# A change to a kernel

A Trainium2 kernel in raw Bass. Each change is traced through the code before it is run; then its result is given, and at the end why.

## The inputs

From the reference program:

~~~python
kernel_name = 'mk_conv_seq_d1_conv_nhwc192_e599f2'
_drawn_inputs = setup_inputs
def setup_inputs(seed: int = 0):
    np.random.seed(seed)
    _w = jnp.asarray
    def _rec_inputs():
        import jax
        import jax.numpy as jnp
        _gk = jax.random.key(seed)
        x = 7.572e-06 + 1 * jax.random.normal(jax.random.fold_in(_gk, 1), (16, 56, 56, 192), jnp.float32)
        return x
    x = _rec_inputs()
    def _L0_conv_setup():
        import jax, jax.numpy as jnp
        import numpy as np
        WS = 7
        SHIFT = 3
        NH = 6
        def layernorm(x, w, b, eps=1e-05):
            mu = jnp.mean(x, axis=-1, keepdims=True)
            var = jnp.var(x, axis=-1, keepdims=True)
            return (x - mu) * jax.lax.rsqrt(var + eps) * w + b
        key = jax.random.key(seed)
        ks = jax.random.split(key, 8)
        B, H, W, C = (16, 56, 56, 192)
        hid = 4 * C
        s = lambda k, shape, fan: jax.random.normal(k, shape, jnp.float32) * fan ** (-0.5)
        return {'x': jax.random.normal(ks[0], (B, H, W, C), jnp.float32), 'ln1_w': jnp.ones((C,), jnp.float32), 'ln1_b': jnp.zeros((C,), jnp.float32), 'qkv_w': s(ks[1], (C, 3 * C), C), 'qkv_b': jnp.zeros((3 * C,), jnp.float32), 'proj_w': s(ks[2], (C, C), C), 'proj_b': jnp.zeros((C,), jnp.float32), 'ln2_w': jnp.ones((C,), jnp.float32), 'ln2_b': jnp.zeros((C,), jnp.float32), 'mlp_w1': s(ks[3], (C, hid), C), 'mlp_b1': jnp.zeros((hid,), jnp.float32), 'mlp_w2': s(ks[4], (hid, C), hid), 'mlp_b2': jnp.zeros((C,), jnp.float32)}
    _L0_conv_all = _L0_conv_setup()
    _L0_conv_in = {k: v for k, v in _L0_conv_all.items() if k in ('ln1_w', 'ln1_b', 'qkv_w', 'qkv_b', 'proj_w', 'proj_b', 'ln2_w', 'ln2_b', 'mlp_w1', 'mlp_b1', 'mlp_w2', 'mlp_b2', )}
    del _L0_conv_all
    return {
        "x": x,
        "L0_conv_ln1_w": _L0_conv_in["ln1_w"],
        "L0_conv_ln1_b": _L0_conv_in["ln1_b"],
        "L0_conv_qkv_w": _L0_conv_in["qkv_w"],
        "L0_conv_qkv_b": _L0_conv_in["qkv_b"],
        "L0_conv_proj_w": _L0_conv_in["proj_w"],
        "L0_conv_proj_b": _L0_conv_in["proj_b"],
        "L0_conv_ln2_w": _L0_conv_in["ln2_w"],
        "L0_conv_ln2_b": _L0_conv_in["ln2_b"],
        "L0_conv_mlp_w1": _L0_conv_in["mlp_w1"],
        "L0_conv_mlp_b1": _L0_conv_in["mlp_b1"],
        "L0_conv_mlp_w2": _L0_conv_in["mlp_w2"],
        "L0_conv_mlp_b2": _L0_conv_in["mlp_b2"],
    }
def setup_inputs(seed=0):
    import zlib
    import numpy as np
    out = dict(_drawn_inputs(seed))
    spreads = {'L0_conv_ln1_w': (1.0, 0.2),
     'L0_conv_ln1_b': (0.0, 0.1),
     'L0_conv_qkv_b': (0.0, 0.1),
     'L0_conv_proj_b': (0.0, 0.1),
     'L0_conv_ln2_w': (1.0, 0.2),
     'L0_conv_ln2_b': (0.0, 0.1),
     'L0_conv_mlp_b1': (0.0, 0.1),
     'L0_conv_mlp_b2': (0.0, 0.1)}
    factors = {}
    for name, (base, spread) in spreads.items():
        noise = np.random.default_rng([zlib.crc32(name.encode()), seed]).standard_normal(out[name].shape)
        drawn = base * np.exp(spread * noise) if base else spread * noise
        out[name] = jnp.asarray(drawn.astype(out[name].dtype))
    for name, factor in factors.items():
        out[name] = (out[name] * factor).astype(out[name].dtype)
    return out
~~~

## The kernel

This version passes the check below. Parts that the changes do not touch are left out, as marked.

~~~python
from contextlib import ExitStack
import numpy as np
import concourse.bass as bass
from concourse import mybir
ALU = mybir.AluOpType
ACT = mybir.ActivationFunctionType
AX = mybir.AxisListType
F32 = mybir.dt.float32
F32R = mybir.dt.float32r
IMAGES, SIDE, C = 16, 56, 192
WS, SHIFT, HEADS = 7, 3, 6
HD = C // HEADS
TOK = WS * WS
ROWS_W = SIDE // WS
GROUPS = IMAGES * ROWS_W
WIN = ROWS_W
PAIRS = WIN // 2
WIDE = 64
EVEN = TOK + 1
N = WIN * EVEN
PAIR = WIDE + TOK
COLS = WIN * WIDE
M = WIN * TOK
BLOCKS = 4
PART = M // BLOCKS
HID = 4 * C
KC = HID // 128
A, B = 128, C - 128
# ... lines 29 to 34 stand in the diff
        def sb(name, shape, dt=F32):
            return ctx.enter_context(nc.sbuf_tensor(name, shape, dt))
        def sem(name):
            return ctx.enter_context(nc.semaphore(name))
        ident = sb("ident", [128, 128])
        raw_qkv = sb("raw_qkv", [128, 2, 3 * C])
        raw_proj = sb("raw_proj", [128, 2, C])
        raw_w1 = sb("raw_w1", [128, 2, HID])
        w2 = sb("w2", [128, KC, C])
        wqkv = sb("wqkv", [128, 4, 3 * C], F32R)
        wproj = sb("wproj", [128, 4, C], F32R)
        w1 = sb("w1", [128, 4, HID], F32R)
        lnw = sb("lnw", [128, 2, 2])
        lnb = sb("lnb", [128, 2, 2])
# ... lines 49 to 54 stand in the diff
        eps = sb("eps", [PART, BLOCKS])
        xin = sb("xin", [PART, 2, BLOCKS, C])
        xb = sb("xb", [PART, 2, BLOCKS, C])
        st1 = sb("st1", [PART, BLOCKS, 6])
        mv1 = sb("mv1", [PART, BLOCKS, 2])
        ve1 = sb("ve1", [PART, BLOCKS])
        rs1 = sb("rs1", [PART, BLOCKS])
        z1 = sb("z1", [PART, BLOCKS, C])
# ... lines 63 to 77 stand in the diff
        st2 = sb("st2", [PART, BLOCKS, 6])
        mv2 = sb("mv2", [PART, BLOCKS, 2])
        ve2 = sb("ve2", [PART, BLOCKS])
        rs2 = sb("rs2", [PART, BLOCKS])
        z2 = sb("z2", [PART, BLOCKS // 2, 2 * C])
        zh2 = sb("zh2", [128, 2, M], F32R)
        zl2 = sb("zl2", [128, M], F32R)
        g = sb("g", [128, KC, M])
        yT = sb("yT", [128, 2, M])
        yo = sb("yo", [PART, 2, BLOCKS, C])
# ... lines 88 to 104 stand in the diff
        ident_ready = sem("ident_ready")
        twice_ready = sem("twice_ready")
        w_hi = sem("w_hi")
# ... lines 108 to 114 stand in the diff
        stored = [sem("stored0"), sem("stored1")]
        bn1, mv1_done, ve1_done, rs1_done, z1_done = map(sem, ("bn1", "mv1_done", "ve1_done", "rs1_done", "z1_done"))
        bn2, mv2_done, ve2_done, rs2_done, z2_done = map(sem, ("bn2", "mv2_done", "ve2_done", "rs2_done", "z2_done"))
        t1_done, zh1_done, zl1_done = map(sem, ("t1_done", "zh1_done", "zl1_done"))
# ... lines 119 to 121 left out
        qk_ready = sem("qk_ready")
        v_done = sem("v_done")
        v_ready = sem("v_ready")
        s_done = sem("s_done")
        smax = sem("smax")
        s_sub = sem("s_sub")
        p_exp = sem("p_exp")
        p_sum = sem("p_sum")
        p_rcp = sem("p_rcp")
        p_norm = [sem("p_norm_pool"), sem("p_norm_dve")]
        pt_done = sem("pt_done")
        pt_ready = sem("pt_ready")
        pv_done = sem("pv_done")
        oh_ready = sem("oh_ready")
        ol_ready = sem("ol_ready")
# ... lines 137 to 140 left out
        g_done = sem("g_done")
# ... lines 142 to 144 left out
        yo_done = sem("yo_done")
        def wait(eng, s, per_group, group, k):
            v = group * per_group + k
            if not isinstance(v, int) or v > 0:
                eng.wait_ge(s, v)
        def span(p):
            return slice(PART * p, PART * (p + 1))
        def windows(cols, stride, n):
            return cols.rearrange("p (w t) -> p w t", t=stride)[:, :, 0:n]
        def in_windows(cols):
            return cols.rearrange("p (w t) -> p w t", t=WIDE)[:, :, 0:TOK]\
                       .rearrange("p w (r c) -> p w r c", c=WS)
        def in_rows(cols):
            return cols.rearrange("p (r w c) -> p w r c", r=WS, w=WIN)
        def blocks_of(cols, odd):
# ... lines 160 to 169 stand in the diff
            turn = (WS - SHIFT) * SIDE - SHIFT
            for lo, hi, src in ((0, turn, top + SHIFT), (turn, M - SHIFT, low), (M - SHIFT, M, top)):
                while lo < hi:
                    blk, at = divmod(lo, PART)
                    whole = 0 if at else (hi - lo) // PART
                    n, blocks = (PART, whole) if whole else (min(hi - lo, PART - at), 1)
                    yield at, n, slice(blk, blk + blocks), src * C, [[C, n], [PART * C, blocks], [1, C]]
                    lo += n * blocks
                    src = src + n * blocks
        def iterations(eng, body, last=GROUPS - 4):
            for i in range(3):
                body(i, i % 2)
            with eng.Fori(0, (last - 2) // 2) as j:
# ... lines 183 to 186 left out
        def attends(i):
            return not isinstance(i, int) or i < GROUPS
        def feeds(i):
            return not isinstance(i, int) or i > 0
        def more(i):
# ... lines 192 to 201 stand in the diff
            yield qk[:, :, A:C], w[:, 2 * A:2 * C].rearrange("p (a n) -> p a n", n=B)
            yield raw[:, 2 * C:3 * C], w[:, 2 * C:3 * C]
        QKV, PROJ_W, W1, W2 = range(4)
        LOADS = (4, 2, 4, 1)
        NLN1, NCONST = 7, 5 + KC
        Q0, K0, V0, QK1, V1, HID0 = range(6)
        block = ctx.enter_context(nc.Block())
        @block.sync
        def _(sp):
            def small(dst, v, lo, shape, loaded):
                sp.dma_start(dst, bass.AP(v.tensor, v.offset + lo, shape)).then_inc(loaded, 16)
            def load_norm(dst, v, loaded):
# ... lines 214 to 219 left out
            def load_weight(n, raw, w):
                sp.dma_start(raw[:, 0, :], w[0:A, :]).then_inc(weight_loaded[n], 16)
                cols = w.shape[1]
                sp.dma_start(raw[:, 1, :], bass.AP(w.tensor, w.offset + A * cols, [[0, 2], [cols, B], [1, cols]]))\
                  .then_inc(weight_loaded[n], 16)
# ... lines 225 to 242 left out
            sp.dma_start(w2[:, :, :], mlp_w2.rearrange("(k p) n -> p k n", p=128))\
              .then_inc(weight_loaded[W2], 16)
            def body(i, parity):
# ... lines 246 to 250 left out
                if feeds(i):
                    prev = i - 1
                    wait(sp, yo_done, 2, prev, 2)
# ... lines 254 to 260 left out
        def _(pool):
# ... lines 262 to 266 left out
            for n in range(2):
                pool.wait_ge(twice_ready, n + 1)
                pool.affine_select(out=twice[:, :], in_=twice[:, :], compare_op=ALU.not_equal, fill=1.0, base=-B * n,
                                   pattern=[[-1, B]], channel_multiplier=1).then_inc(twice_ready, 1)
            for t in (zh1[:, 0, :], zh1[:, 1, :], zl1[:, :]):
                pool.memset(t.bitcast(F32).rearrange("p (w t) -> p w t", t=WIDE)[:, :, TOK:WIDE], 0.0)
            pool.memset(qA[:, N:], 0.0)
# ... lines 274 to 287 stand in the diff
                wait(pool, used, 1, grp - 1, 1)
                pool.tensor_tensor(ve[:, :], mv[:, :, 1], eps[:, :], ALU.add).then_inc(ve_done, 1)
# ... lines 290 to 300 stand in the diff
                    if more(i + 1):
                        rstd(mv1, ve1, rs1, mv1_done, ve1_done, rs1_done, i + 2, z1_done)
                    rstd(mv2, ve2, rs2, mv2_done, ve2_done, rs2_done, i, z2_done)
            iterations(pool, body)
# ... lines 305 to 312 stand in the diff
                last.then_inc(bn, 1)
                wait(dve, bn, 1, grp, 1)
                dve.nop(nofuse=True)
                for p in range(BLOCKS):
                    last = dve.bn_aggr(mv[:, p, :], st[:, p, :])
                last.then_inc(mv_done, 1)
            def norm_apply(src, mv, rs, pieces, grp, mv_done, rs_done, z_done):
                wait(dve, rs_done, 1, grp, 1)
                wait(dve, mv_done, 1, grp, 1)
                for z, p, features in pieces:
                    last = dve.tensor_scalar(z, src[:, p, features], mv[:, p, 0:1], rs[:, p:p + 1],
                                             ALU.subtract, ALU.mult)
                last.then_inc(z_done, 1)
            def low_parts1(grp):
                wait(dve, zh1_done, 2, grp, 1)
                dve.tensor_tensor(in_windows(zl1[:, :]), in_rows(ps[:, T1, 0:M]), in_windows(zh1[:, 0, :]).bitcast(F32),
                                  ALU.subtract).then_inc(zl1_done, 1)
                wait(dve, zh1_done, 2, grp, 2)
                dve.tensor_tensor(in_windows(zh1[0:64, 1, :]), in_rows(ps[64:128, T1 + 1, 0:M]),
                                  in_windows(zh1[64:128, 1, :]).bitcast(F32), ALU.subtract).then_inc(zl1_done, 1)
            def low_parts2(grp):
                wait(dve, zh2_done, 3, grp, 1)
                dve.tensor_tensor(zl2[:, :], ps[:, T2, 0:M], zh2[:, 0, :].bitcast(F32), ALU.subtract)\
                   .then_inc(zl2_done, 1)
                for odd in range(2):
                    hi, lo = slice(64 * odd, 64 * odd + 64), slice(64 - 64 * odd, 128 - 64 * odd)
                    wait(dve, zh2_done, 3, grp, 2 + odd)
# ... lines 340 to 342 left out
            def stats1(grp, parity):
                wait(dve, x_loaded[parity], 16 * MOVES, grp // 2, 16 * MOVES)
                wait(dve, z1_done, 1, grp - 1, 1)
                norm_stats(xin[:, parity, :, :], st1, mv1, bn1, mv1_done, grp)
            def apply1(grp, parity):
                wait(dve, t1_done, 1, grp - 1, 1)
                pieces = [(z1[:, p, :], p, slice(0, C)) for p in range(BLOCKS)]
                norm_apply(xin[:, parity, :, :], mv1, rs1, pieces, grp, mv1_done, rs1_done, z1_done)
            def offset_bias(n, tiles):
# ... lines 352 to 354 left out
                last.then_inc(bias_ready, 1)
            def low_weight(n, pieces):
                dve.wait_ge(w_hi, n + 1)
                for lo, raw, hi, weight in pieces:
                    if weight is None:
                        last = dve.tensor_tensor(lo, raw, hi.bitcast(F32), ALU.subtract)
                    else:
                        last = dve.scalar_tensor_tensor(lo, raw, weight, hi.bitcast(F32), ALU.mult, ALU.subtract)
# ... lines 363 to 365 left out
            low_weight(QKV, [(lo, raw, hi, lnw[:, 0, part:part + 1]) for part in range(2)
                             for (raw, lo), (_, hi) in zip(qkv_pieces(raw_qkv[:, part, :], wqkv[:, 2 * part + 1, :]),
                                                           qkv_pieces(raw_qkv[:, part, :], wqkv[:, 2 * part, :]))])
            low_parts1(0)
            dve.wait_ge(ln1_loaded, 16 * NLN1)
            offset_bias(0, ((128, slice(Q0, QK1 + 1)), (B, slice(V1, V1 + 1))))
# ... lines 372 to 390 stand in the diff
                                  src[:, 2 * half:2 * half + 2, :], ALU.add).then_inc(add_done, 1)
            def result(prev, parity, half):
                if half == 0:
                    wait(dve, stored[parity], 16 * MOVES, prev // 2, 0)
# ... lines 395 to 413 stand in the diff
                    dve.wait_ge(consts_loaded, 16 * NCONST)
                    offset_bias(1, ((128, slice(HID0, HID0 + KC)),))
                if attends(i):
# ... lines 417 to 419 left out
                if more(i + 1) and attends(i):
                    stats1(i + 2, parity)
# ... lines 422 to 435 stand in the diff
                    wait(dve, xb_done, 1, i, 1)
                    wait(dve, yo_done, 2, i - 2, 2)
                    wait(dve, z2_done, 1, i - 1, 1)
                    for half in range(2):
                        wait(dve, proj_done, 2, i, half + 1)
                        residual(half, PROJ[half], xb[:, parity, :, :], x2[:, parity, :, :], x2_done)
                    wait(dve, x2_done, 2, i, 2)
                    norm_stats(x2[:, parity, :, :], st2, mv2, bn2, mv2_done, i)
                if feeds(i):
# ... lines 445 to 455 left out
        def _(act):
            def high_parts1(grp):
                wait(act, t1_done, 1, grp, 1)
                act.activation(in_windows(zh1[:, 0, :]), in_rows(ps[:, T1, 0:M]), ACT.Copy).then_inc(zh1_done, 1)
                act.activation(in_windows(zh1[64:128, 1, :]), in_rows(ps[64:128, T1 + 1, 0:M]), ACT.Copy)\
                   .then_inc(zh1_done, 1)
            def high_parts2(grp):
                wait(act, t2_done, 1, grp, 1)
                act.activation(zh2[:, 0, :], ps[:, T2, 0:M], ACT.Copy).then_inc(zh2_done, 1)
                for odd in range(2):
                    hi = slice(64 * odd, 64 * odd + 64)
# ... lines 467 to 499 stand in the diff
                act.activation(yT[:, part, :], ps[:, Y[part], 0:M], ACT.Identity, bias=b2[:, part:part + 1])\
                   .then_inc(yT_ready, 1)
            def high_weight(n, pieces):
                act.wait_ge(weight_loaded[n], 16 * LOADS[n])
                for hi, raw, weight in pieces:
                    last = act.activation(hi, raw, ACT.Copy, scale=weight)
                last.then_inc(w_hi, 1)
            def high_mlp_weights():
                high_weight(W1, [(w1[:, 2 * part, :], raw_w1[:, part, :], lnw[:, 1, part:part + 1]) for part in range(2)])
            high_weight(QKV, [(hi, raw, lnw[:, 0, part:part + 1]) for part in range(2)
# ... lines 510 to 516 stand in the diff
            act.wait_ge(pads_ready, 2)
            def body(i, parity):
                prev = i - 1
                if attends(i):
                    values(i)
                if feeds(i):
# ... lines 523 to 532 stand in the diff
                    act.activation(spare[:, :], ident[0:1, 0:1], ACT.Gelu).then_inc(spare_done, 1)
                    for m in range(KC):
                        wait(act, h_done, KC, prev, m + 1)
                        act.activation(g[:, m, :], ps[:, H[m], 0:M], ACT.Gelu, bias=biasf[:, HID0 + m:HID0 + m + 1])\
# ... lines 537 to 561 stand in the diff
                    high_mlp_weights()
                    act.wait_ge(bias_ready, 2)
                if more(i):
# ... lines 565 to 568 left out
        def _(pe):
            def transposes1():
                for p in range(BLOCKS):
                    for part in range(2):
# ... lines 573 to 575 left out
            def transposes2():
                for p in range(BLOCKS):
                    a0 = (C + B) * (p % 2)
                    pe.transpose(ps[:, T2, span(p)], z2[:, p // 2, a0:a0 + A], ident[0:PART, 0:PART])
                for h in range(BLOCKS // 2):
                    last = pe.transpose(ps[:, T2 + 1, span(h)], z2[:, h, A:A + 2 * B], ident[0:PART, 0:PART])
                last.then_inc(t2_done, 1)
            def offsets(n, raw, tiles):
                for col, p0, c0, m in tiles:
                    dst = ps[p0:p0 + m, OFFSETS[n], col:col + 1]
# ... lines 586 to 591 stand in the diff
                    act_, part = operands[n]
                    for s, per_group, group, k in waits.get(n, ()):
                        wait(pe, s, per_group, group, k)
                    if tokens is None:
                        last = pe.matmul(dst, cols(w, part), act_ if zh is zh2 else windows(act_, WIDE, EVEN),
                                         start=(n == 0), stop=(n == 4))
                    else:
                        last = pe.matmul(dst, act_[:, tokens], cols(w, part), start=(n == 0), stop=(n == 4))
                return last
            def qk(i, tiles):
# ... lines 602 to 610 stand in the diff
            def v(i):
                wait(pe, x2_done, 2, i - 1, 1)
                for p in range(PAIRS):
                    last = project(ps[0:PAIR + 1, V + p // 2, 256 * (p % 2):256 * (p % 2) + C], zh1, zl1, wqkv,
# ... lines 615 to 633 stand in the diff
                                   passes=passes, waits=waits)
# ... lines 635 to 642 stand in the diff
                for m in first:
                    chunk(m, (2,), {2: [(zl2_done, 2, prev, 1)]})
                for m in first:
                    chunk(m, (3, 4), {3: [(zh2_done, 3, prev, 3), (zl2_done, 2, prev, 2)]}).then_inc(h_done, 1)
                for m in range(len(first), KC):
                    chunk(m, range(5)).then_inc(h_done, 1)
            def mlp2_wide(prev):
                for k in range(KC):
                    wait(pe, g_done, KC, prev, k + 1)
                    last = pe.matmul(ps[:, Y[0], 0:M], w2[:, k, 0:A], g[:, k, :], start=(k == 0), stop=(k == KC - 1))
                last.then_inc(y_done, 1)
            def mlp2_narrow(prev):
                for k in range(KC):
                    half = slice(64 * (k % 2), 64 * (k % 2) + 64)
                    last = pe.matmul(ps[half, Y[1], 0:M], w2[:, k, A:C], g[:, k, :], start=(k < 2), stop=(k >= KC - 2))
                last.then_inc(y_done, 1)
            def turn_result(prev):
                wait(pe, yT_ready, 2, prev, 2)
                for p in range(BLOCKS):
                    bank, c0 = TY[p // 2], 256 * (p % 2)
                    pe.transpose(ps[0:PART, bank, c0:c0 + A], yT[:, 0, span(p)], ident[:, :])
                    last = pe.matmul(ps[0:PART, bank, c0 + A:c0 + C], yT[:, 1, span(p)], twice[:, :], start=True,
                                     stop=True)
# ... lines 666 to 701 stand in the diff
                        last.then_inc(proj_done, 1)
            pe.wait_ge(ident_ready, 2)
            wait(pe, z1_done, 1, 0, 1)
            transposes1()
            pe.wait_ge(weight_loaded[QKV], 16 * LOADS[QKV])
            pe.wait_ge(ln1_loaded, 16 * NLN1)
            offsets(0, raw_qkv, ((Q0, 0, 0, A), (K0, 0, C, A), (V0, 0, 2 * C, A), (QK1, 0, A, B),
                                 (QK1, B, C + A, B), (V1, 0, 2 * C + A, B)))
            pe.wait_ge(pads_ready, 1)
# ... lines 711 to 749 stand in the diff
                if feeds(i):
                    mlp2_narrow(prev)
                if more(i):
                    qk(i + 1, (2,))
                if attends(i):
                    proj(i)
                if feeds(i):
                    turn_result(prev)
                if more(i):
# ... lines 759 to 775 left out
~~~

## The check

Each version is built for the chip and then run in the instruction-level simulator with its race detector on. The run must end, and the outputs must be finite and agree with the reference within bounds. A version can fail by a data race, a semaphore race, a deadlock, NaN or inf, wrong values, a read of memory that it has not written, or a refusal by the build. The simulator fills memory that was never written with NaN and refuses most reads of bytes that still belong to an earlier tile. The race detector takes semaphore waits and drains, with what follows from them, as order. Queue order serves between TensorE's matmuls and transposes, except in the row-tile case below; on another engine it does not order a compute instruction's write after an earlier compute instruction's read, whatever the distance. It also counts as data races, when nothing orders them, two engines on one PSUM bank and 32-partition quadrant, reads included; two matmuls from different row tiles of one tiling mode into one bank and quadrant; and two Pool instructions in which different Q7 cores both read or both write the same 16 partitions, the cores being counted from each operand's start partition. A wait on an engine's compute instruction covers its earlier compute instructions. Most reads of SBUF or PSUM bytes last written under another tensor's name are refused, padding included.

## Change 1, to the kernel above

~~~diff
--- before.py
+++ after.py
@@ -29,6 +29,9 @@
 SCALE = float(HD) ** -0.5
 EPS = 1e-5
 MOVES = 5
+SLOTS = (0, 1, 2, 4, 3, 5)
+TILES = 2 * HEADS
+OUTER = 8
 def swin_kernel(nc, x, ln1_w, ln1_b, qkv_w, qkv_b, proj_w, proj_b, ln2_w, ln2_b, mlp_w1, mlp_b1, mlp_w2,
                 mlp_b2, out):
     with ExitStack() as ctx:
@@ -49,6 +52,7 @@
         bias = sb("bias", [128, 5 + KC])
         biasf = sb("biasf", [128, 5 + KC])
         projb = sb("projb", [PART, C])
+        projbv = sb("projbv", [PART, C])
         b2 = sb("b2", [128, 2])
         twice = sb("twice", [128, B])
         mhalf = sb("mhalf", [PART, BLOCKS])
@@ -63,15 +67,15 @@
         zh1 = sb("zh1", [128, 2, COLS], F32R)
         zl1 = sb("zl1", [128, COLS], F32R)
         qA = sb("qA", [128, N + WIDE - EVEN])
-        qB = sb("qB", [64, N + WIDE - EVEN])
-        kA = sb("kA", [128, WIN, 4, TOK])
-        kB = sb("kB", [64, WIN, 2, TOK])
-        vd = sb("vd", [128, PAIRS, 3, 2, 2, HD])
-        prob = sb("prob", [128, PAIRS, HEADS, 64])
-        mx = sb("mx", [128, PAIRS, HEADS])
-        psum_row = sb("psum_row", [128, PAIRS, HEADS])
-        rcp = sb("rcp", [128, PAIRS, HEADS])
-        pt = sb("pt", [128, PAIRS, 3, 2, TOK])
+        qB = sb("qB", [128, N + WIDE - EVEN])
+        kA = sb("kA", [128, N])
+        kB = sb("kB", [128, N])
+        vt = sb("vt", [PAIR + 1, PAIRS, C])
+        prob = sb("prob", [128, 2 * TILES, 64])
+        mx = sb("mx", [128, 2 * TILES])
+        psum_row = sb("psum_row", [128, 2 * TILES])
+        rcp = sb("rcp", [128, 2 * TILES])
+        pt = sb("pt", [128, 2 * TILES, TOK])
         oh = sb("oh", [128, 2, M], F32R)
         ol = sb("ol", [128, M], F32R)
         x2 = sb("x2", [PART, 2, BLOCKS, C])
@@ -88,17 +92,18 @@
         spare = sb("spare", [1, 1])
         ps = ctx.enter_context(nc.psum_tensor("ps", [128, 8, 512], F32))
         QK = (0, 1, 6)
-        V = 3
-        S = (5, 2, 0, 1)
+        V = 2
+        S = (4, 5, 0, 1, 0, 1)
         T2 = 6
-        H = (5, 2, 3, 4, 7, 6)
-        Y = (5, 2)
-        TY = (5, 2)
-        T1 = 3
-        TP = (0, 1, 7, 6)
-        PV = (0, 1)
-        PROJ = (3, 7)
-        OFFSETS = (5, 7)
+        H = (4, 5, 2, 3, 7, 6)
+        Y = (4, 5)
+        TY = (4, 5)
+        T1 = 0
+        TP = (2, 6)
+        PV = 0
+        PROJ = (2, 7)
+        OFFSETS = (4, 7)
+        PROJ_OFFSET = 7
         ln1_loaded = sem("ln1_loaded")
         consts_loaded = sem("consts_loaded")
         weight_loaded = [sem(f"{w}_loaded") for w in ("qkv", "proj", "w1", "w2")]
@@ -108,7 +113,8 @@
         w_lo = sem("w_lo")
         bias_mm = sem("bias_mm")
         bias_ready = sem("bias_ready")
-        zeroed = sem("zeroed")
+        projb_mm = sem("projb_mm")
+        projb_ready = sem("projb_ready")
         pads_ready = sem("pads_ready")
         eps_ready = sem("eps_ready")
         x_loaded = [sem("x_loaded0"), sem("x_loaded1")]
@@ -160,10 +166,12 @@
             return cols.rearrange("p (h e t) -> p h e t", e=2, t=PART)[:, :, odd, :]
         def stacked(cols):
             return cols.rearrange("p (h t) -> p h t", t=PART)
-        def half_rows(cols, half):
-            return cols.rearrange("p (r c) -> p r c", r=WS)[:, :, SIDE // 2 * half:SIDE // 2 * (half + 1)]
-        def outputs(half, part):
-            return ps[:, PV[half], part * M // 2:(part + 1) * M // 2].rearrange("p (r c) -> p r c", r=WS)
+        def by_window_parity(cols):
+            return cols.rearrange("p (u w c) -> p w u c", w=2, c=WS)
+        def outputs(part):
+            return ps[:, PV:PV + 2, part * M // 2:(part + 1) * M // 2].rearrange("p w (u c) -> p w u c", c=WS)
+        def half_of(t, half):
+            return t[:, TILES * half:TILES * (half + 1)]
         def moves(image_rows, win_row):
             top = (image_rows * SIDE + win_row * WS + SHIFT) * SIDE
             low = (image_rows * SIDE + ((win_row + 1) % ROWS_W) * WS) * SIDE
@@ -192,10 +200,9 @@
             return not isinstance(i, int) or i < GROUPS - 1
         def normalise(eng, i, half):
             wait(eng, p_rcp, 2, i, half + 1)
-            for p in (2 * half, 2 * half + 1):
-                eng.tensor_tensor(prob[:, p, :, 0:TOK], prob[:, p, :, 0:TOK],
-                                  rcp[:, p, :].unsqueeze(2).broadcast_to([128, HEADS, TOK]), ALU.mult)\
-                   .then_inc(p_norm[half], 1)
+            eng.tensor_tensor(half_of(prob, half)[:, :, 0:TOK], half_of(prob, half)[:, :, 0:TOK],
+                              half_of(rcp, half).unsqueeze(2).broadcast_to([128, TILES, TOK]), ALU.mult)\
+               .then_inc(p_norm[half], 1)
         def qkv_pieces(raw, w):
             qk = raw[:, 0:2 * C].rearrange("p (a n) -> p a n", n=C)
             yield qk[:, :, 0:A], w[:, 0:2 * A].rearrange("p (a n) -> p a n", n=A)
@@ -274,14 +281,13 @@
             pool.memset(qB[:, N:], 0.0).then_inc(pads_ready, 1)
             pool.memset(mhalf[:, :], -0.5)
             pool.memset(eps[:, :], EPS).then_inc(eps_ready, 1)
-            pool.memset(vd[:], 0.0)
-            pool.memset(prob[:, :, :, TOK:], 0.0).then_inc(pads_ready, 1)
+            pool.memset(prob[:, :, TOK:], 0.0).then_inc(pads_ready, 1)
             pool.wait_ge(eps_ready, 1)
             def add_proj_bias(grp, parity):
                 wait(pool, x_loaded[parity], 16 * MOVES, grp // 2, 16 * MOVES)
                 wait(pool, x2_done, 2, grp - 2, 2)
                 pool.tensor_tensor(xb[:, parity, :, :], xin[:, parity, :, :],
-                                   projb[:, :].unsqueeze(1).broadcast_to([PART, BLOCKS, C]), ALU.add)\
+                                   projbv[:, :].unsqueeze(1).broadcast_to([PART, BLOCKS, C]), ALU.add)\
                     .then_inc(xb_done, 1)
             def rstd(mv, ve, rs, mv_done, ve_done, rs_done, grp, used):
                 wait(pool, mv_done, 1, grp, 1)
@@ -290,11 +296,12 @@
                 wait(pool, ve_done, 1, grp, 1)
                 pool.tensor_tensor(rs[:, :], ve[:, :], mhalf[:, :], ALU.pow).then_inc(rs_done, 1)
             rstd(mv1, ve1, rs1, mv1_done, ve1_done, rs1_done, 0, z1_done)
-            pool.wait_ge(consts_loaded, 16 * NCONST)
+            pool.wait_ge(projb_ready, 1)
             add_proj_bias(0, 0)
             rstd(mv1, ve1, rs1, mv1_done, ve1_done, rs1_done, 1, z1_done)
             def body(i, parity):
                 if more(i):
+                    wait(pool, z2_done, 1, i - 1, 1)
                     add_proj_bias(i + 1, 1 - parity)
                 if attends(i):
                     normalise(pool, i, 0)
@@ -305,8 +312,6 @@
         @block.vector
         def _(dve):
             dve.memset(b2[B:128, 1:2], 0.0)
-            dve.memset(kA[:], 0.0)
-            dve.memset(kB[:], 0.0).then_inc(zeroed, 1)
             def norm_stats(src, st, mv, bn, mv_done, grp):
                 for p in range(BLOCKS):
                     last = dve.bn_stats(st[:, p, :], src[:, p, :])
@@ -372,19 +377,27 @@
             stats1(1, 1)
             low_weight(PROJ_W, [(wproj[:, 2 * part + 1, :], raw_proj[:, part, :], wproj[:, 2 * part, :], None)
                                 for part in range(2)])
+            dve.wait_ge(consts_loaded, 16 * NCONST)
+            dve.wait_ge(projb_mm, 1)
+            dve.tensor_tensor(projbv[:, :], ps[0:PART, PROJ_OFFSET, 0:C], projb[:, :], ALU.add).then_inc(projb_ready, 1)
             def low_mlp_weights():
                 low_weight(W1, [(w1[:, 2 * part + 1, :], raw_w1[:, part, :], w1[:, 2 * part, :], lnw[:, 1, part:part + 1])
                                 for part in range(2)])
-            def scores(i, pairs):
-                wait(dve, pt_done, PAIRS, i - 1, PAIRS)
-                for p in pairs:
-                    s = ps[:, S[p], 0:HEADS * TOK].rearrange("p (h k) -> p h k", k=TOK)
-                    wait(dve, s_done, PAIRS, i, p + 1)
-                    dve.tensor_reduce(mx[:, p, :], s, AX.X, ALU.max).then_inc(smax, 1)
-                    wait(dve, smax, PAIRS, i, p + 1)
-                    dve.tensor_tensor(prob[:, p, :, 0:TOK], s,
-                                      mx[:, p, :].unsqueeze(2).broadcast_to([128, HEADS, TOK]), ALU.subtract)\
-                       .then_inc(s_sub, 1)
+            def scores(i, part):
+                if part == 0:
+                    slots, src = slice(0, OUTER), ps[:, S[0]:S[1] + 1, 0:PAIRS * TOK]
+                    wait(dve, pt_done, 2, i - 1, 2)
+                else:
+                    slots, src = slice(OUTER, 2 * TILES), ps[:, S[2]:S[3] + 1, 0:2 * PAIRS * TOK]
+                wait(dve, s_done, 2, i, part + 1)
+                src = src.rearrange("p r (q k) -> p r q k", k=TOK)
+                peak, p = mx[:, slots], prob[:, slots, 0:TOK]
+                n = slots.stop - slots.start
+                dve.tensor_reduce(peak, src, AX.X, ALU.max).then_inc(smax, 1)
+                wait(dve, smax, 2, i, part + 1)
+                dve.tensor_tensor(p.rearrange("p (r q) k -> p r q k", r=2), src,
+                                  peak.rearrange("p (r q) -> p r q", r=2).unsqueeze(3)
+                                      .broadcast_to([128, 2, n // 2, TOK]), ALU.subtract).then_inc(s_sub, 1)
             def residual(half, bank, src, dst, add_done):
                 dve.tensor_tensor(dst[:, 2 * half:2 * half + 2, :],
                                   ps[0:PART, bank, :].rearrange("p (q n) -> p q n", n=256)[:, :, 0:C],
@@ -395,19 +408,18 @@
                 wait(dve, ty_done, 2, prev, half + 1)
                 residual(half, TY[half], x2[:, parity, :, :], yo[:, parity, :, :], yo_done)
             def row_sums(i, half):
-                wait(dve, p_exp, 2, i, half + 1)
-                pairs = slice(2 * half, 2 * half + 2)
-                dve.tensor_reduce(psum_row[:, pairs, :], prob[:, pairs, :, 0:TOK], AX.X, ALU.add).then_inc(p_sum, 1)
+                wait(dve, p_exp, 2, i, 2)
+                dve.tensor_reduce(half_of(psum_row, half), half_of(prob, half)[:, :, 0:TOK], AX.X, ALU.add)\
+                   .then_inc(p_sum, 1)
                 wait(dve, p_sum, 2, i, half + 1)
-                dve.reciprocal(rcp[:, pairs, :], psum_row[:, pairs, :]).then_inc(p_rcp, 1)
+                dve.reciprocal(half_of(rcp, half), half_of(psum_row, half)).then_inc(p_rcp, 1)
             def body(i, parity):
                 prev = i - 1
                 if attends(i):
-                    scores(i, (0, 1))
+                    scores(i, 0)
+                    scores(i, 1)
                 if feeds(i):
                     low_parts2(prev)
-                if attends(i):
-                    scores(i, (2, 3))
                 if more(i):
                     apply1(i + 1, 1 - parity)
                 if not feeds(i):
@@ -422,14 +434,11 @@
                 if more(i):
                     low_parts1(i + 1)
                 if attends(i):
-                    for half in range(2):
-                        wait(dve, oh_ready, 4, i, 2 * half + 2)
-                        dve.scalar_tensor_tensor(half_rows(ol[:, :], half), outputs(half, 0), biasf[:, V0:V0 + 1],
-                                                 half_rows(oh[:, 0, :], half).bitcast(F32), ALU.add, ALU.subtract)\
-                           .then_inc(ol_ready, 1)
-                        dve.scalar_tensor_tensor(half_rows(oh[64:128, 1, :], half), outputs(half, 1)[0:64],
-                                                 biasf[0:64, V1:V1 + 1], half_rows(oh[0:64, 1, :], half).bitcast(F32),
-                                                 ALU.add, ALU.subtract).then_inc(ol_ready, 1)
+                    wait(dve, oh_ready, 2, i, 2)
+                    dve.tensor_tensor(by_window_parity(ol[:, :]), outputs(0), by_window_parity(oh[:, 0, :]).bitcast(F32),
+                                      ALU.subtract).then_inc(ol_ready, 1)
+                    dve.tensor_tensor(by_window_parity(oh[64:128, 1, :]), outputs(1)[0:64],
+                                      by_window_parity(oh[0:64, 1, :]).bitcast(F32), ALU.subtract).then_inc(ol_ready, 1)
                 if not feeds(i):
                     low_mlp_weights()
                 if attends(i):
@@ -467,33 +476,22 @@
                     act.activation(blocks_of(zh2[hi, 1, :], odd), stacked(ps[hi, T2 + 1, 0:M // 2]), ACT.Copy)\
                        .then_inc(zh2_done, 1)
             def heads_45(grp):
-                wait(act, s_done, PAIRS, grp - 1, PAIRS)
+                wait(act, s_done, 2, grp - 1, 2)
                 wait(act, qk_done, 3, grp, 1)
-                for h in range(2):
-                    r, s = slice(32 * h, 32 * h + 32), slice(64 + 32 * h, 96 + 32 * h)
-                    act.activation(kB[r, :, h, :], windows(ps[s, QK[2], 0:N], EVEN, TOK), ACT.Identity,
-                                   bias=biasf[s, QK1:QK1 + 1])
-                act.activation(qB[:, 0:N], ps[0:64, QK[2], 0:N], ACT.Identity, bias=biasf[0:64, QK1:QK1 + 1])\
+                act.activation(kB[64:128, :], ps[64:128, QK[2], 0:N], ACT.Identity, bias=biasf[64:128, QK1:QK1 + 1])
+                act.activation(qB[64:128, 0:N], ps[0:64, QK[2], 0:N], ACT.Identity, bias=biasf[0:64, QK1:QK1 + 1])\
                    .then_inc(qk_ready, 1)
             def heads_0123(grp):
                 wait(act, qk_done, 3, grp, 2)
-                for h in range(4):
-                    r = slice(32 * h, 32 * h + 32)
-                    act.activation(kA[r, :, h, :], windows(ps[r, QK[1], 0:N], EVEN, TOK), ACT.Identity,
-                                   bias=biasf[r, K0:K0 + 1])
+                act.activation(kA[:, :], ps[:, QK[1], 0:N], ACT.Identity, bias=biasf[:, K0:K0 + 1])
                 wait(act, qk_done, 3, grp, 3)
                 act.activation(qA[:, 0:N], ps[:, QK[0], 0:N], ACT.Identity, bias=biasf[:, Q0:Q0 + 1])\
                    .then_inc(qk_ready, 1)
             def values(i):
                 wait(act, v_done, 1, i, 1)
-                wait(act, pv_done, 2, i - 1, 2)
-                vps = ps[:, V:V + 2, :].rearrange("p b (q n) -> p (b q) n", n=256)
-                for w in range(2):
-                    for par in range(2):
-                        src = vps[64 * w:64 * w + TOK, :, 0:C].rearrange("p q (j e d) -> p q j e d", j=3, e=2)
-                        last = act.activation(vd[64 * par:64 * par + TOK, :, :, w, par, :], src[:, :, :, par, :],
-                                              ACT.Copy)
-                last.then_inc(v_ready, 1)
+                wait(act, pv_done, 1, i - 1, 1)
+                act.activation(vt[:, :, :], ps[0:PAIR + 1, V:V + 2, :].rearrange("p b (q n) -> p (b q) n", n=256)[:, :, 0:C],
+                               ACT.Copy).then_inc(v_ready, 1)
             def feature_result(prev, part):
                 wait(act, y_done, 2, prev, part + 1)
                 wait(act, ty_done, 2, prev - 1, 2)
@@ -510,7 +508,6 @@
                               for raw, hi in qkv_pieces(raw_qkv[:, part, :], wqkv[:, 2 * part, :])])
             high_parts1(0)
             act.wait_ge(bias_ready, 1)
-            act.wait_ge(zeroed, 1)
             heads_45(0)
             heads_0123(0)
             high_weight(PROJ_W, [(wproj[:, 2 * part, :], raw_proj[:, part, :], 1.0) for part in range(2)])
@@ -523,10 +520,9 @@
                     wait(act, h_done, KC, prev - 1, KC)
                     high_parts2(prev)
                 if attends(i):
-                    for half in range(2):
-                        pairs = slice(2 * half, 2 * half + 2)
-                        wait(act, s_sub, PAIRS, i, 2 * half + 2)
-                        act.activation(prob[:, pairs, :, 0:TOK], prob[:, pairs, :, 0:TOK], ACT.Exp, scale=SCALE)\
+                    for part, slots in enumerate((slice(0, OUTER), slice(OUTER, 2 * TILES))):
+                        wait(act, s_sub, 2, i, part + 1)
+                        act.activation(prob[:, slots, 0:TOK], prob[:, slots, 0:TOK], ACT.Exp, scale=SCALE)\
                            .then_inc(p_exp, 1)
                 if feeds(i):
                     wait(act, spare_done, 2, prev - 1, 2)
@@ -537,25 +533,24 @@
                            .then_inc(g_done, 1)
                     wait(act, spare_done, 2, prev, 1)
                     act.activation(spare[:, :], ident[0:1, 0:1], ACT.Exp).then_inc(spare_done, 1)
-                    feature_result(prev, 0)
-                if attends(i):
-                    wait(act, pv_done, 2, i - 1, 2)
-                    for p in range(PAIRS):
-                        wait(act, pt_done, PAIRS, i, p + 1)
-                        act.activation(pt[:, p, :, :, :],
-                                       ps[:, TP[p], 0:384].rearrange("p (j w q) -> p j w q", j=3, w=2)[:, :, :, 0:TOK],
-                                       ACT.Copy).then_inc(pt_ready, 1)
                 if more(i):
                     wait(act, v_done, 1, i, 1)
                     high_parts1(i + 1)
+                if feeds(i):
+                    feature_result(prev, 0)
+                if attends(i):
+                    wait(act, pv_done, 1, i - 1, 1)
+                    for half in range(2):
+                        wait(act, pt_done, 2, i, half + 1)
+                        act.activation(half_of(pt, half).rearrange("p (r s) q -> p r s q", r=2),
+                                       ps[:, TP[half]:TP[half] + 2, 0:384]
+                                       .rearrange("p r (s t) -> p r s t", t=64)[:, :, :, 0:TOK],
+                                       ACT.Copy).then_inc(pt_ready, 1)
                 if attends(i):
                     wait(act, proj_done, 2, i - 1, 2)
-                    for half in range(2):
-                        wait(act, pv_done, 2, i, half + 1)
-                        act.activation(half_rows(oh[:, 0, :], half), outputs(half, 0), ACT.Identity,
-                                       bias=biasf[:, V0:V0 + 1]).then_inc(oh_ready, 1)
-                        act.activation(half_rows(oh[0:64, 1, :], half), outputs(half, 1)[0:64], ACT.Identity,
-                                       bias=biasf[0:64, V1:V1 + 1]).then_inc(oh_ready, 1)
+                    wait(act, pv_done, 1, i, 1)
+                    act.activation(by_window_parity(oh[:, 0, :]), outputs(0), ACT.Copy).then_inc(oh_ready, 1)
+                    act.activation(by_window_parity(oh[0:64, 1, :]), outputs(1)[0:64], ACT.Copy).then_inc(oh_ready, 1)
                 if feeds(i):
                     feature_result(prev, 1)
                 else:
@@ -586,6 +581,11 @@
                     pe.matmul(dst, raw[:, 0, c0:c0 + m], lnb[:, n, 0:1], start=True, stop=False)
                     last = pe.matmul(dst, raw[0:64, 1, c0:c0 + m], lnb[0:64, n, 1:2], start=False, stop=True)
                 last.then_inc(bias_mm, 1)
+            def proj_offset():
+                dst = ps[0:PART, PROJ_OFFSET, 0:C]
+                pe.matmul(dst, biasf[:, V0:V0 + 1].broadcast_to([A, PART]), raw_proj[:, 0, :], start=True, stop=False)
+                pe.matmul(dst, biasf[0:B, V1:V1 + 1].broadcast_to([B, PART]), raw_proj[0:B, 1, :], start=False, stop=True)\
+                  .then_inc(projb_mm, 1)
             def project(dst, zh, zl, w, cols, tokens=None, passes=range(5), waits={}):
                 operands = ((zh[:, 0, :], 0), (zh[:, 0, :], 1), (zl[:, :], 0), (zh[:, 1, :], 2), (zh[:, 1, :], 3))
                 for n in passes:
@@ -602,9 +602,9 @@
                 wait(pe, zh1_done, 2, i, 2)
                 wait(pe, zl1_done, 2, i, 2)
                 if tiles == (2,):
-                    wait(pe, pt_ready, PAIRS, i - 1, PAIRS)
+                    wait(pe, pt_ready, 2, i - 1, 2)
                 else:
-                    wait(pe, ol_ready, 4, i - 1, 4)
+                    wait(pe, ol_ready, 2, i - 1, 2)
                 for t in tiles:
                     project(ps[:, QK[t], 0:N], zh1, zl1, wqkv, lambda w, part: w[:, part, 128 * t:128 * t + 128])\
                         .then_inc(qk_done, 1)
@@ -615,19 +615,20 @@
                                    lambda w, part: w[:, part, 2 * C:3 * C],
                                    tokens=slice(2 * WIDE * p, 2 * WIDE * p + PAIR + 1))
                 last.then_inc(v_done, 1)
-            def s(i, pairs):
-                if 0 in pairs:
-                    wait(pe, qk_ready, 2, i, 2)
-                for lo, n, q, k in ((0, 4, qA, kA), (4, 2, qB, kB)):
-                    for p in pairs:
-                        if lo == 0 and p < 2:
-                            wait(pe, yo_done, 2, i - 2, p + 1)
+            def s(i):
+                wait(pe, qk_ready, 2, i, 2)
+                wait(pe, yo_done, 2, i - 2, 2)
+                for q, k, heads, row, col in ((qA, kA, (0, 1, 2, 3), 0, 0), (qB, kB, (4, 5), 64, PAIRS * TOK)):
+                    for half in range(2):
                         for w in range(2):
-                            c0, r = (2 * p + w) * EVEN, slice(64 * w, 64 * w + 64)
-                            last = pe.matmul(ps[r, S[p], lo * TOK:(lo + n) * TOK], q[:, c0:c0 + WIDE],
-                                             k[:, 2 * p + w, :, :].rearrange("p h k -> p (h k)"), start=True, stop=True)
-                        if lo:
-                            last.then_inc(s_done, 1)
+                            at = col + (2 * half + w) * TOK
+                            for e in range(2):
+                                c0 = (4 * half + 2 * e + w) * EVEN
+                                for n, h in enumerate(heads):
+                                    r = slice(row + 32 * n, row + 32 * n + 32)
+                                    last = pe.matmul(ps[64 * e:64 * e + 64, S[h], at:at + TOK], q[r, c0:c0 + WIDE],
+                                                     k[r, c0:c0 + TOK], start=True, stop=True)
+                    last.then_inc(s_done, 1)
             def mlp1(prev):
                 def chunk(m, passes, waits={}):
                     return project(ps[:, H[m], 0:M], zh2, zl2, w1, lambda w, part: w[:, part, 128 * m:128 * m + 128],
@@ -635,8 +636,8 @@
                 first = range(3)
                 wait(pe, zh2_done, 3, prev, 1)
                 for m in first:
-                    if m < 2 and attends(prev + 1):
-                        wait(pe, s_sub, PAIRS, prev + 1, m + 1)
+                    if m == 0 and attends(prev + 1):
+                        wait(pe, s_sub, 2, prev + 1, 1)
                     if m == 2 and attends(prev + 1):
                         wait(pe, v_ready, 1, prev + 1, 1)
                     chunk(m, (0, 1))
@@ -666,36 +667,42 @@
                     if p % 2:
                         last.then_inc(ty_done, 1)
             def turn_probs(i):
-                for p in range(PAIRS):
-                    wait(pe, p_norm[p // 2], 2, i, p % 2 + 1)
-                    if p >= 2:
-                        wait(pe, g_done, KC, i - 1, p + 3)
-                    for j in range(3):
-                        last = pe.transpose(ps[:, TP[p], 128 * j:128 * j + PAIR],
-                                            prob[0:PAIR, p, 2 * j:2 * j + 2, :].rearrange("p h k -> p (h k)"),
+                wait(pe, v_ready, 1, i, 1)
+                for half in range(2):
+                    wait(pe, p_norm[half], 1, i, 1)
+                    if feeds(i):
+                        wait(pe, g_done, KC, i - 1, 2 * half + 4)
+                    for n in range(TILES // 2):
+                        b = TILES // 2 * half + n
+                        last = pe.transpose(ps[:, TP[half] + n // 3, 128 * (n % 3):128 * (n % 3) + PAIR],
+                                            prob[0:PAIR, 2 * b:2 * b + 2, :].rearrange("p w k -> p (w k)"),
                                             ident[0:PAIR, 0:PAIR])
                     last.then_inc(pt_done, 1)
             def pv(i):
-                wait(pe, v_ready, 1, i, 1)
-                for p in range(PAIRS):
-                    wait(pe, pt_ready, PAIRS, i, p + 1)
-                    for w in range(2):
-                        for j in range(3):
-                            r = slice(64 * (j % 2), 64 * (j % 2) + 64)
-                            c0 = (2 * (p % 2) + w) * WS
-                            last = pe.matmul(outputs(p // 2, j // 2)[r, :, c0:c0 + WS],
-                                             vd[:, p, j, w, :, :].rearrange("p e d -> p (e d)"),
-                                             pt[:, p, j, w, :], start=True, stop=True)
-                    if p % 2:
-                        last.then_inc(pv_done, 1)
+                if more(i):
+                    wait(pe, zl1_done, 2, i + 1, 2)
+                for half in range(2):
+                    wait(pe, pt_ready, 2, i, half + 1)
+                    pe.nop(nofuse=True)
+                    for pp in range(2):
+                        for e in range(2):
+                            for n in range(3):
+                                slot = 3 * half + n
+                                h, b, p = SLOTS[slot], 2 * slot + pp, 2 * pp + e
+                                cols = slice(32 * (h % 4), 32 * (h % 4) + 32)
+                                for w in range(2):
+                                    r = slice(64 * w, 64 * w + TOK)
+                                    dst = ps[cols, PV + w, h // 4 * M // 2:(h // 4 + 1) * M // 2]\
+                                        .rearrange("p (r q c) -> p q r c", q=PAIRS, c=WS)[:, p]
+                                    last = pe.matmul(dst, vt[r, p, HD * h:HD * h + HD], pt[r, 2 * b + e, :], start=True,
+                                                     stop=True)
+                last.then_inc(pv_done, 1)
             def proj(i):
-                if more(i):
-                    wait(pe, zl1_done, 2, i + 1, 2)
                 if isinstance(i, int) and i == 0:
                     pe.wait_ge(w_lo, PROJ_W + 1)
-                wait(pe, oh_ready, 4, i, 3)
+                wait(pe, oh_ready, 2, i, 1)
                 for p in range(BLOCKS):
-                    waits = {} if p else {2: [(ol_ready, 4, i, 3)], 3: [(oh_ready, 4, i, 4), (ol_ready, 4, i, 4)]}
+                    waits = {} if p else {2: [(ol_ready, 2, i, 1)], 3: [(ol_ready, 2, i, 2)]}
                     last = project(ps[0:PART, PROJ[p // 2], 256 * (p % 2):256 * (p % 2) + C], oh, ol, wproj,
                                    lambda w, part: w[:, part, :], tokens=span(p), waits=waits)
                     if p % 2:
@@ -711,39 +718,38 @@
             pe.wait_ge(w_lo, QKV + 1)
             qk(0, (2,))
             qk(0, (1, 0))
+            pe.wait_ge(weight_loaded[PROJ_W], 16 * LOADS[PROJ_W])
+            pe.wait_ge(bias_ready, 1)
+            proj_offset()
             pe.wait_ge(pads_ready, 2)
             def body(i, parity):
                 prev = i - 1
                 if attends(i):
                     v(i)
-                    s(i, (0, 1))
+                    s(i)
                 if feeds(i):
                     wait(pe, z2_done, 1, prev, 1)
                     wait(pe, x2_done, 2, prev, 2)
                     if attends(i):
                         wait(pe, qk_ready, 2, i, 2)
                     transposes2()
-                if attends(i):
-                    s(i, (2, 3))
-                if feeds(i):
                     if isinstance(prev, int) and prev == 0:
                         pe.wait_ge(weight_loaded[W2], 16 * LOADS[W2])
                         pe.wait_ge(w_lo, W1 + 1)
                         pe.wait_ge(twice_ready, 3)
                     mlp1(prev)
-                    mlp2_wide(prev)
                 else:
                     pe.wait_ge(weight_loaded[W1], 16 * LOADS[W1])
                     pe.wait_ge(consts_loaded, 16 * NCONST)
+                    pe.wait_ge(projb_ready, 1)
                     offsets(1, raw_w1, [(HID0 + k, 0, 128 * k, 128) for k in range(KC)])
                     pe.wait_ge(bias_ready, 2)
                 if more(i):
                     wait(pe, z1_done, 1, i + 1, 1)
-                    if feeds(i):
-                        wait(pe, g_done, KC, prev, 4)
-                    else:
-                        wait(pe, v_ready, 1, i, 1)
+                    wait(pe, s_sub, 2, i, 2)
                     transposes1()
+                if feeds(i):
+                    mlp2_wide(prev)
                 if attends(i):
                     turn_probs(i)
                     pv(i)
~~~

### Trace

1. Hunks in order.
 - Constants: `SLOTS`, `TILES = 12`, `OUTER = 8`.
 - Buffers: `projbv` is new. `qB` gets 128 rows, `kA`/`kB` become flat, `vt` replaces `vd`, and `prob`, `mx`, `psum_row`, `rcp`, `pt` are indexed by 24 slots.
 - PSUM map: V 2-3, S 4,5,0,1,0,1, H 4,5,2,3,7,6, Y/TY 4,5, T1 0-1, TP 2-3 and 6-7, PV 0-1, PROJ 2,7, offsets 4,7,7.
 - Semaphores: `zeroed` goes; `projb_mm` and `projb_ready` arrive.
 - Helpers: `by_window_parity`, `outputs`, `half_of`; `normalise` is one instruction per half.
 - Pool: the `vd` memset goes, `projbv` is used, and a `z2_done` wait is added.
 - DVE: `projbv` add, two-part `scores`, row sums per half, and `ol` without bias.
 - ACT: plain copies for `kA`, `kB`, `qB`, `vt`; two exps; `high_parts1` moves ahead of `feature_result(prev, 0)`.
 - PE: `proj_offset`, row-tiled `s` and `pv`, new `turn_probs`, and `mlp2_wide` after `transposes1`.

2. Slot algebra. `s` writes window 4*half+2e+w at partitions 64e, column `col + (2*half+w)*49`. Part 0 reads banks 4,5 with four tiles each: slots 0-3 are head 0, slots 4-7 head 1. Part 1 reads banks 0,1 over 392 columns: bank 0 holds heads 2 then 4, bank 1 heads 3 then 5. The order 0,1,2,4,3,5 equals `SLOTS`. Both 64-row column tiles are written, so all 128 partitions read by `tensor_reduce` are fresh. The largest query slice is 350:414, the exact width 400+14. Columns 400:414 come from the Pool memsets on all rows of `qA` and `qB`, before `pads_ready`.

3. Probabilities onward. `turn_probs` takes b = 6*half+n, reading slots 2b and 2b+1, which are w = 0 and 1. The transpose puts key k of window parity w on partition 64w+k and query e on column 64e+q. The copy index is 12*half+6r+s with n = 3r+s//2, e = s%2, hence 2b+e. `pv` uses b = 2*slot+pp and `pt[r, 2 * b + e, :]`: equal. `vt[64w+t, p]` holds window 2p+w with p = 2pp+e, also equal. Each 128-column block is written to column 112, and the copy reads 0-48 and 64-112, so nothing unwritten is read.

4. Output layout. `dst` puts (r, q, c) in bank w. `outputs` views u = 4r+q. `by_window_parity` lands at 14u+7w+c = 56r+7(2q+w)+c, the row-major token. Heads 4,5 use columns 196-391 on partitions 0-63, matching `outputs(1)[0:64]`.

5. Is the value bias lost? Normalised rows sum to 1, so it passes unchanged into the projection as bv·Wproj. `proj_offset` forms that from `biasf` V0 (128 rows) and V1 (64 rows), both written before `bias_ready` 1. DVE adds `projb` after `consts_loaded`. Pool waits `projb_ready` before its first use of `projbv`. Closed.

6. Do row tiles meet in one bank? Heads 0-3 use rows 0,32,64,96 and banks 4,5,0,1. Heads 4,5 have `row = 64`, giving rows 64 and 96 and banks 0 and 1, the same row tiles as heads 2 and 3. In `pv`, row tile 64w writes only bank `PV + w`. Between uses of banks 0,1 there are waits: qk to s by `qk_ready` 2, s to T1 by `s_sub` 2, T1 to pv by `zl1_done`, pv to the next qk by `ol_ready` 2. No collision. Completion of the last matmul covers its predecessors, since the Trainium skill's TensorE page has matmuls completing in program order.

7. The other banks, middle trip i = 10.
 - v(10) writes 2,3: `x2_done` of 9 frees bank 2, and `pt_ready` of 9, awaited in `qk(i, (2,))`, frees 3.
 - s writes 4,5: `yo_done` of 8 frees them.
 - transposes2 writes 6,7: `qk_ready` and `x2_done` free them.
 - mlp1 writes 4,5 after `s_sub` 1, then 2,3 after `v_ready`, then 7,6 after `zh2_done` and `zl2_done`.
 - `turn_probs` half 0 waits `g_done` 4 (banks 4,5,2,3), half 1 waits 6.
 - qk tile 2 takes bank 6 after `pt_ready` 2. proj takes 2,7 behind pv's `pt_ready` waits.
 
 ACT and DVE on `outputs` are kept apart by `oh_ready` 2. `low_parts1` uses bank 0 after count 1 of `high_parts1` and bank 1 after count 2.

8. First and last trips. At i = 0, bank 7 goes from `proj_offset` to `offsets(1)`: PE waits `projb_ready`. It then waits `bias_ready` 2 before TP uses bank 7. At i = GROUPS there is no `s`, hence no printed `yo_done` wait before mlp1 takes banks 4,5 last used by TY. PE waits `z2_done` of the last group, whose DVE position relative to `result` is in left-out lines. The old map also had H[0:2] equal to TY (banks 5,2), so the change adds no new pairing there.

9. Reuse in SBUF. `scores` waits `pt_done` 2 of i-1, which follows `p_norm`, `p_rcp`, `p_exp`, `s_sub`. That covers `prob`, `mx`, `psum_row`, `rcp`. `vt` and `pt` wait `pv_done` of i-1. `heads_45` waits `s_done` 2 before overwriting K and Q. `oh` waits `proj_done`. `kB[0:64]` and `qB[0:64, 0:N]` are never written in the printed lines, but `s` reads only rows 64-127.

10. Can the reordering deadlock? PE: transposes1, mlp2_wide, turn_probs, pv. ACT: exp, gelu, `high_parts1`, `feature_result(prev, 0)`, `pt` copies. `high_parts1` needs only `t1_done`, issued before `mlp2_wide`. pv needs `zl1_done` of i+1, which follows `high_parts1`. transposes1 needs `z1_done`, produced by DVE's `apply1` after `low_parts2`, itself needing only transposes2. Pool's new wait for `z2_done` of i-1 feeds p_norm(i); PE's trip i already waits for the same z2. At i = 0 its value is 0, so it is skipped. On startup `projb_mm` precedes the DVE wait, and PE needs only the weight DMA and `bias_ready` 1. No cycle shows.

11. Operand legality. The `scores` subtract has three free dims at most, as `in_windows` already uses. Does `tensor_reduce(peak, src)` with a flat [128, 8] output against a [128, 2, 4, 49] input pass? Element counts and order agree: 8 and 8, 16 and 16. The Trainium skill does not say whether shapes must match, so a small risk remains. The stationary broadcast `biasf[:, V0:V0 + 1].broadcast_to([A, PART])` is a step-0 fp32 read within one partition. DVE's new PSUM reads have one PSUM input each. Pool touches only SBUF.

12. Weighing. No fault is established. The riskiest new access is `pv` writing banks 0,1 just after T1 in row tiles. It is closed by `wait(pe, zl1_done, 2, i + 1, 2)` and by the `PV + w` bank choice. Residual risk lies in the flat reduce output and the row-tiled instructions. The forecast is a pass.

Verdict before the run: it passes the check (chance of passing: 79 in 100).

### Result

The version passed the check. It also gave the right result on a Trainium2 chip.

## Why change 1 passed

A near version failed with a data race:

~~~text
RaceCondition: Serialization hazard (Pool instruction with Q7 core 4 writing SBUF partitions 64-79 then Pool instruction with Q7 core 0 writing SBUF partitions 64-79): the earlier instruction is Pool instruction #14 and engine Pool is only synchronized with Pool instructions through #9 when the current instruction issues; two Q7 cores both reading, or both writing, the same 16 SBUF partitions at the same time can corrupt data and hang the Pool engine (seen on trn2 hardware). Make the Pool engine wait for the earlier instruction's completion before it issues the current one.
Earlier instruction:
I-425 :  PL Memset out=[dt.float32@qA_set+400:[[414, 128], [1, 14]]] mode=Const constant=0 
[cut]
~~~

From that version to this one:

~~~diff
--- before.py
+++ after.py
@@ -279,5 +279,5 @@
                 pool.memset(t.bitcast(F32).rearrange("p (w t) -> p w t", t=WIDE)[:, :, TOK:WIDE], 0.0)
             pool.memset(qA[:, N:], 0.0)
-            pool.memset(qB[64:128, N:], 0.0).then_inc(pads_ready, 1)
+            pool.memset(qB[:, N:], 0.0).then_inc(pads_ready, 1)
             pool.memset(mhalf[:, :], -0.5)
             pool.memset(eps[:, :], EPS).then_inc(eps_ready, 1)
@@ -435,8 +435,7 @@
                     low_parts1(i + 1)
                 if attends(i):
-                    wait(dve, oh_ready, 2, i, 1)
+                    wait(dve, oh_ready, 2, i, 2)
                     dve.tensor_tensor(by_window_parity(ol[:, :]), outputs(0), by_window_parity(oh[:, 0, :]).bitcast(F32),
                                       ALU.subtract).then_inc(ol_ready, 1)
-                    wait(dve, oh_ready, 2, i, 2)
                     dve.tensor_tensor(by_window_parity(oh[64:128, 1, :]), outputs(1)[0:64],
                                       by_window_parity(oh[0:64, 1, :]).bitcast(F32), ALU.subtract).then_inc(ol_ready, 1)
@@ -685,4 +684,5 @@
                 for half in range(2):
                     wait(pe, pt_ready, 2, i, half + 1)
+                    pe.nop(nofuse=True)
                     for pp in range(2):
                         for e in range(2):
~~~

The heads 4 and 5 queries now live on rows 64-127 of `qB`, so its pad columns on those rows must be zeroed next to the pads of `qA`. That is the easiest place to break: only rows 64-127 are read by `s`, which invites a memset that starts at 64.

This version keeps `pool.memset(qB[:, N:], 0.0)`. It starts at partition 0, as `pool.memset(qA[:, N:], 0.0)` does, so in both core 4 writes 64-79 and core 0 writes 0-15. No two cores write the same 16 partitions, and no wait is needed between them.

The near version had `qB[64:128, N:]`. Counted from start 64, core 0 writes 64-79. The message names core 4 writing those partitions in the earlier I-425, the memset of `qA_set+400`, then core 0 writing them with no wait on I-425. The later instruction is cut from the message; it is that `qB` memset, which directly follows: of the Pool instructions printed from there on, it alone starts at 64. The rule comes from the message and the stated check: two cores, one 16-partition group, with no wait, although the bytes belong to different tensors.

The other two hunks between the versions, DVE's `oh_ready` waits and PE's `nop`, do not touch Pool and so have no part in this message. In PSUM, the `zl1_done` wait, `PV + w` and DVE's wait for `oh_ready` 2 are among what keeps banks 0 and 1 ordered.

The trace in hindsight. The forecast was right. Steps 6 and 7 decided it, and their bank orders recount correctly.

The Pool risk was missed: step 2 notes the memsets "on all rows" and step 11 says "Pool touches only SBUF", but no step counts Q7 cores.

Step 1 calls the writes of `kA`, `kB` and `qB` plain copies, but they are `ACT.Identity` with a bias; only `vt` is an `ACT.Copy`. Step 10 is false twice. "`high_parts1` needs only `t1_done`": the body also has `wait(act, v_done, 1, i, 1)`. "itself needing only transposes2": `low_parts2` waits `zh2_done` up to 3, which ACT's `high_parts2` raises. Both producers come earlier in the trip, so no cycle follows.

Step 8 rested on left-out lines, as it said; step 5 rested on the mostly left-out body of `offset_bias`. The pass settles the flat reduce output of step 11 and the last-trip order of step 8 for the checker.

To carry over. When a change moves live rows to a higher partition, count the Q7 cores from each Pool operand's start partition and compare them with neighbouring Pool instructions that no wait separates, even when they write different tensors.
